# A change to a kernel

A Trainium2 kernel in raw Bass. Each change is traced through the code before it is run; then its result is given, and at the end why.

## The inputs

From the reference program:

~~~python
kernel_name = 'mk_gnn_resnorm_d2_gnn_r8_c708e9'
~~~

The reference program's inputs, by name, type and shape:

~~~text
x: float32 [12500, 128]
src: int32 [200000]
dst: int32 [200000]
edge_attr3_1x32: float32 [200000, 1, 32]
edge_type_5: int32 [200000]
edge_weight1: float32 [200000, 1]
L0_gnn_w1: float32 [640, 128]
L0_gnn_b1: float32 [640]
L0_gnn_g1: float32 [128]
L0_gnn_be1: float32 [128]
L0_gnn_w2: float32 [640, 128]
L0_gnn_b2: float32 [640]
L0_gnn_g2: float32 [128]
L0_gnn_be2: float32 [128]
L1_gnn_W_in: float32 [128, 128]
L1_gnn_Wf1: float32 [32, 128]
L1_gnn_bf1: float32 [128]
L1_gnn_Wf2: float32 [128, 128]
L1_gnn_bf2: float32 [128]
L1_gnn_Wo1: float32 [128, 128]
L1_gnn_bo1: float32 [128]
L1_gnn_Wo2: float32 [128, 128]
L1_gnn_bo2: float32 [128]
~~~

## The kernel

This version passes the check below. Parts that the changes do not touch are left out, as marked.

~~~python
import numpy as np
import concourse.bass as bass
from concourse import mybir
from contextlib import ExitStack
N, E, D, T, RBF = 12500, 200000, 128, 5, 32
EPS = 1e-5
P = 128
TD = T * D
WINDOW = 128
GROUP_TILES = 4
GROUP_EDGES = GROUP_TILES * P
HALF_TILES = 2 * GROUP_TILES
# ... lines 13 to 43 left out
ROW = D + 16
# ... lines 45 to 75 left out
def gnn_program(nc, dram, out):
# ... lines 77 to 80 left out
    with ctx:
        def sb(name, shape, dt=f32):
            return ctx.enter_context(nc.sbuf_tensor(name, shape, dt))
        def pb(name, shape):
            return ctx.enter_context(nc.psum_tensor(name, shape, f32))
        def sem(name):
            return ctx.enter_context(nc.semaphore(name))
        table = [nc.dram_tensor(f"messages_{i}", (NPAD, TD), f32).ap() for i in range(2)]
        node_rows = nc.dram_tensor("node_rows", (NPAD, D), f32).ap()
        htable = nc.dram_tensor("h_in", (NBUF, D), f32).ap()
# ... lines 91 to 103 left out
        span_bc = sb("span_bc", [P, GROUPS], i32)
        flag_f = sb("flag_f", [P, 1])
        flag_i = sb("flag_i", [P, 1], i32)
        edge_rows = sb("edge_rows", [P, 2 * HALF_TILES * ROW])
        onehot = sb("onehot", [P, 2, HALF_TILES, WINDOW])
        work = sb("work", [P, 10 * WIDE])
        x_onehot = sb("x_onehot", [P, GROUP_TILES, WIDE])
        x_rem = sb("x_rem", [P, GROUP_TILES])
        h_stage = sb("h_stage", [P, 2, P])
        ones_d = sb("ones_d", [P, P])
        iota_f = sb("iota_f", [P, WIDE])
        part_i = sb("part_i", [P, 1], i32)
        part_f = sb("part_f", [P, 1])
        w_types = [sb(f"w_types_{i}", [P, TD]) for i in range(2)]
        b_types = [sb(f"b_types_{i}", [P, TD]) for i in range(2)]
        gamma = [sb(f"gamma_{i}", [P, 1]) for i in range(2)]
        beta = [sb(f"beta_{i}", [P, 1]) for i in range(2)]
        w_in = sb("w_in", [P, D])
# ... lines 122 to 128 stand in the diff
        bias_rows, filter_rows = (sb(name, [3, D], bf16) for name in ("bias_rows", "filter_rows"))
        ones_rows = sb("ones_rows", [3, P], bf16)
        cut_stage = sb("cut_stage", [P, 2, HALF_TILES])
        wo1 = sb("wo1", [P, D])
        bo1 = sb("bo1", [P, 1])
        wo2 = sb("wo2", [P, D])
        src_high = sb("src_high", [P, COLS], bf16)
        earlier = sb("earlier", [P, P], bf16)
        ones_b = sb("ones_b", [P, P], bf16)
        first_place = sb("first_place", [P, PARTS, HOT])
        block_end = sb("block_end", [P, PARTS])
        block_end_i = sb("block_end_i", [P, 1], i32)
        beyond_blocks = sb("beyond_blocks", [P, 1])
        bn_mv = sb("bn_mv", [P, 2])
        bn_scale = sb("bn_scale", [P, 1])
        bn_shift = sb("bn_shift", [P, 1])
        bn_tmp = sb("bn_tmp", [P, 2])
        eps_col = sb("eps_col", [P, 1])
# ... lines 147 to 154 left out
        half_cols = HALF_TILES * D
# ... lines 156 to 175 left out
        abs_z, relu_z, log_z, soft = (stage5[:, a] for a in range(4))
        soft_halves = [stage5[:, 3], stage5[:, 2]]
# ... lines 178 to 218 left out
        ps_b = [banks[:, (4 + i) * WIDE:(5 + i) * WIDE] for i in range(4)]
        ps_z = [ps_a[0][:, j * WIDE:(j + 1) * WIDE] for j in range(2)]
        ps_w = [ps_a[1][:, j * WIDE:(j + 1) * WIDE] for j in range(2)]
        sum_banks = [(ps_b[0], ps_b[1], ps_b[3], ps_a[0][:, WIDE:2 * WIDE]), 2 * (ps_b[3], ps_a[0][:, WIDE:2 * WIDE])]
        ps_sums = [[[bank[:, j * WINDOW:(j + 1) * WINDOW] for j in range(2)] for bank in of_pass] for of_pass in sum_banks]
        lanes = ps_a[2].rearrange("p (j n) -> p j n", j=2)[:, :, 0:HOT]
        ps_extra = ps_b[2]
        ps_node_rows = ps_w
        ps_raw, ps_raw_turned = ps_a[1][:, 0:TD], ps_a[1][:, WIDE + 2 * P:WIDE + 3 * P]
        raw_biased = ps_raw.rearrange("p (t d) -> p t d", t=T)
        ps_raw_sums = [ps_b[2][:, (2 + j) * WINDOW:(3 + j) * WINDOW] for j in range(2)]
        ps_counts = [bank[:, 0:HOT] for bank in ps_b[2:4] + [ps_a[0][:, WIDE:2 * WIDE]]]
        ps_before = [bank[:, 0:HOT] for bank in ps_b[0:2] + [ps_a[0][:, 0:WIDE]]]
        ps_steps = [ps_b[2][:, start:start + n] for start, n in zip(STEP_STARTS[:-1], STEPS_KEPT)] + [ps_b[3][:, 0:STEPS_KEPT[-1]]]
        ps_seg = [ps_b[2][:, 0:P], ps_b[0][:, 0:P], ps_b[1][:, 0:P], ps_w[1][:, 0:P], ps_w[0][:, 0:P]]
        beside_bank = [0, 1, 2, 0]
        ps_h, ps_c = ps_b[0:2], ps_b[2:4]
        ps_mean, ps_hrows, ps_xrows = ps_w[0], ps_w[1], ps_b[2]
# ... lines 237 to 248 stand in the diff
        s_row_ready = [sem(f"rows_ready_{i}") for i in range(2)]
        s_row_out = [sem(f"rows_out_{q}") for q in range(SLOTS)]
        s_clear = sem("acc_cleared")
        s_gather = [[sem(f"gathered_{h}_{j}") for j in range(2)] for h in range(GATHER_SLOTS)]
        s_onehot = [sem(f"onehot_ready_{i}") for i in range(2)]
        s_agg = [sem(f"agg_ready_{i}") for i in range(2)]
        s_acc = [sem(f"acc_done_{i}") for i in range(2)]
        s_xoh = [sem(f"extra_onehot_{i}") for i in range(3)]
        s_xagg = [sem(f"extra_agg_{i}") for i in range(3)]
        s_node_turned, s_node_staged, s_node_out = (sem(n) for n in ("node_rows_turned", "node_rows_staged", "node_rows_out"))
        s_raw_in, s_raw_turned, s_raw_h, s_raw_mm = (sem(n) for n in (
            "raw_rows_in", "raw_turned", "raw_h_ready", "raw_transformed"))
        s_raw_biased, s_raw_picked, s_raw_rows, s_raw_hot, s_raw_agg, s_raw_acc = (sem(n) for n in (
            "raw_biased", "raw_picked", "raw_messages", "raw_onehot", "raw_agg", "raw_added"))
        s_xt_in = sem("x_chunk_in")
        s_y, s_mean, s_yc, s_sq, s_sd, s_rsd = (sem(n) for n in (
            "y_done", "mean_ready", "centred", "squares_summed", "sd_done", "sd_inverted"))
        s_rows, s_x1, s_hrow = sem("rows_turned"), sem("x1_done"), sem("h_rows_ready")
# ... lines 267 to 277 left out
        s_z, s_act, s_soft, s_w, s_msg = (sem(n) for n in (
# ... lines 279 to 291 left out
        SLOT2 = 2
# ... lines 293 to 297 left out
        RANGE_LINKS = 14
# ... lines 299 to 303 left out
        def gathers(p, slot, j, turn):
            missing = 0 if slot < GATHER_SLOTS - 1 else GROUP_TILES - LAST_TILES if j == 0 else GROUP_TILES
            done = (turn + (1 - first_turn(p, slot))) * GROUP_TILES - (missing if isinstance(turn, int) and turn == PAIRS - 1 else 0)
# ... lines 307 to 322 left out
        def _(sp):
# ... lines 324 to 327 left out
            for t, name in ((gamma[0], "g1"), (beta[0], "be1"), (w_types[0], "w1T"), (gamma[1], "g2"),
                            (beta[1], "be2"), (w_types[1], "w2T"), (w_in, "W_in"), (wf2, "Wf2"),
                            (bias, "bo2"), (filter_bias, "bf2"), (wo1, "Wo1"), (bo1, "bo1"), (wo2, "Wo2")):
# ... lines 331 to 333 left out
            sp.dma_start(bf1[:, :], dram["bf1"].rearrange("o d -> d o")).then_inc(s_const_in, 16)
            for t, name, n in ((b_types[0], "b1", TD), (b_types[1], "b2", TD)):
                sp.dma_start(t[:, :], dram[name].broadcast_to([P, n])).then_inc(s_const_in, 16)
            for t, name in ((type_tiles, "etype"), (src_idx[:, :], "src"), (dst_tiles, "dst"), (cutoff[:, :], "cutoff")):
                sp.dma_start(t, dram[name]).then_inc(s_edges_in, 16)
            def store_nodes(n, m, stage):
                blocks = min(4, BLOCKS - 4 * m)
                sp.wait_ge(s_node_staged, n + 1)
                sp.dma_start(node_rows[m * WIDE:m * WIDE + blocks * P, :].rearrange("(b p) n -> p b n", p=P),
                             stage[:, 0:blocks * P].rearrange("p (b n) -> p b n", b=blocks)).then_inc(s_node_out, 16)
            for m in range(CHUNKS):
                store_nodes(m, m, row_stages[m])
            dst_flat = dst_rows.rearrange("(o p) n -> o (p n)", o=1)
            for rnd in range(2):
                def store_messages(n, q):
                    sp.wait_ge(s_row_ready[rnd], n + (1 + SLOT3))
                    sp.dma_start(table[rnd][ds(n * P, P), :], out_rows[:, q, :]).then_inc(s_row_out[q], 16)
                with sp.Fori(0, TRANS_ITERS) as r:
                    for q in range(SLOTS):
                        store_messages(r * SLOTS + q, q)
                for n in range(TRANS_ITERS * SLOTS, BLOCKS):
                    store_messages(n, n % SLOTS)
                for q in range(SLOTS):
                    sp.wait_ge(s_row_out[q], rows_out(rnd, q))
                if rnd == 0:
                    sp.wait_ge(s_bias_split, 11)
                    for rows, parts in ((bias_rows, bias_parts), (filter_rows, filter_parts)):
                        for i in range(3):
                            sp.dma_start(rows[i:i + 1, :], parts[0:1, i, :]).then_inc(s_parts_in, 16)
                    for m in range(CHUNKS):
                        store_nodes(TURNED + m, m, y_row_stage)
            def load_attributes(h, half):
                sp.dma_start(f_sb[:, h, :], dram["attr"][ds(half * (2 * RBF), 2 * RBF), :]).then_inc(s_f_in[h], 16)
            def load_ends(h, half):
                sp.dma_start(dst_bc[:, h, :], dst_flat[0:1, ds(half * COLS_HALF, COLS_HALF)].broadcast_to([P, COLS_HALF])
                             ).then_inc(s_edge_in[h], 16)
            sp.wait_ge(s_range_out, 64)
            def load_x(m):
                sp.dma_start(x_in, dram["xT"][:, ds(m * WIDE, WIDE)]).then_inc(s_xt_in, 16)
            def store_chunk(m):
                sp.wait_ge(s_hrow, m + (1 + SLOT2))
                sp.dma_start(htable[ds(m * WIDE, WIDE), :].rearrange("(b p) n -> p b n", p=P),
                             h_rows.rearrange("p (b n) -> p b n", b=4)).then_inc(s_hout, 16)
                sp.wait_ge(s_x1, m + (1 + SLOT2))
                sp.dma_start(x1_rows[ds(m * P, P), :], x1_stage).then_inc(s_x1out, 16)
            load_x(0)
            sp.wait_ge(s_y, 1)
            load_x(1)
# ... lines 382 to 487 left out
            for m in range(CHUNKS + STORE_LAG):
                if m + 4 < CHUNKS:
                    sp.wait_ge(s_fy, m + (1 + SLOT2))
# ... lines 491 to 500 left out
        def _(pool):
# ... lines 502 to 523 left out
            pool.wait_ge(s_setup, RANGE_LINKS)
# ... lines 525 to 545 left out
            pool.wait_ge(s_setup, RANGE_LINKS + 2)
# ... lines 547 to 557 left out
            def scatter_rows(r, u):
                for h in range(2):
                    pool.wait_ge(s_tagged, r * 2 + (h + 1))
                    for j in range(2):
                        pool.wait_ge(s_msg, r * 4 + (2 * h + j + 1 + SLOT2))
# ... lines 563 to 571 left out
            def normalise(q):
                for b in range(4):
                    row, cols = q * 4 + b, y_rows[q][:, b * P:(b + 1) * P]
                    last = nc.gpsimd.tensor_scalar(cols, cols, ln_mv[:, row, 0:1], ln_rstd[:, row:row + 1],
                                                   ALU.subtract, ALU.mult)
# ... lines 577 to 587 left out
        def _(act):
# ... lines 589 to 593 left out
            for rnd in range(2):
                feat = buf_x if rnd == 0 else buf_a
                act.wait_ge(s_bn[rnd], N // BN_CHUNK + 1)
                nc.scalar.activation(bn_tmp[:, 0:1], bn_mv[:, 1:2], ACT.Sqrt, bias=eps_col[:, 0:1]).then_inc(s_bn_sd, 1)
                act.wait_ge(s_bn[rnd], N // BN_CHUNK + 5)
                def normalised(n, j):
                    act.wait_ge(s_mm_done[rnd], n + 1)
                    nc.scalar.activation(h_stage[:, j % 2, :], feat[:, ds(n * P, P)], ACT.Relu,
                                         bias=bn_shift[:, 0:1], scale=bn_scale[:, 0:1]).then_inc(s_h_ready[rnd], 1)
# ... lines 603 to 607 left out
                for t in range(RAW_ITERS[rnd] * ITER_TILES):
# ... lines 609 to 612 left out
                    nc.scalar.activation(h_stage[:, t % 2, :], ps_raw_turned, ACT.Relu,
                                         bias=bn_shift[:, 0:1], scale=bn_scale[:, 0:1]).then_inc(s_raw_h, 1)
# ... lines 615 to 621 left out
            def sum_squares(m, squared):
                act.wait_ge(s_rows, m + (1 + SLOT2))
                act.wait_ge(s_sd, m + SLOT2)
                for b in range(4):
                    tile = slice(b * P, (b + 1) * P)
                    nc.scalar.activation(squared[:, tile], ps_xrows[:, tile], ACT.Square,
                                         accum_out=square_sum[:, b:b + 1]).then_inc(s_sq, 1)
                act.wait_ge(s_sq, m * 4 + 4)
                act.wait_ge(s_rsd, m + SLOT2)
            def deviation(m):
                sum_squares(m, squares)
                nc.scalar.activation(sd, square_sum, ACT.Sqrt, scale=1.0 / D, bias=eps_col[:, 0:1]).then_inc(s_sd, 1)
            def last_deviation(m):
                sum_squares(m, soft_halves[1][:, 0, :])
                nc.scalar.activation(sd, square_sum, ACT.Ln, scale=1.0 / D, bias=eps_col[:, 0:1]).then_inc(s_sq, 1)
                act.wait_ge(s_sq, CHUNKS * 4 + 1)
                nc.scalar.activation(sd, sd, ACT.Exp, scale=0.5).then_inc(s_sd, 1)
            for m in turns(act, 0, CHUNKS_IN):
                deviation(m)
            def softplus_magnitudes(k):
                for j in range(2):
# ... lines 643 to 654 stand in the diff
                for h in range(2):
                    k, slot = r * 2 + h, r % 2 * 2 + h
                    act.wait_ge(s_cut, k + 4)
                    if r >= 2:
                        act.wait_ge(s_scat[slot], scattered(r // 2))
                    for j in range(2):
                        act.wait_ge(s_hexp, k * 2 + (j + 1))
                        for t in range(GROUP_TILES):
                            i = j * GROUP_TILES + t
                            last = nc.scalar.activation(msg_halves[slot][:, i, 0:D], ps_h[j][:, t * D:(t + 1) * D], ACT.Copy,
                                                        scale=cut_stage[:, h, i:i + 1])
                        last.then_inc(s_hcopy, 1)
                    softplus_magnitudes(k + 1)
                    softplus_logs(k + 1)
            nc.scalar.add_instruction(mybir.InstLoadActFuncSet(
                name=nc.get_next_instruction_name(), engine=mybir.EngineType.Activation, act_func_set_id=EXP_LN_SET))
            softplus_magnitudes(0)
            softplus_logs(0)
# ... lines 673 to 675 left out
            def out_softplus(m, s):
                act.wait_ge(s_fz, m + (1 + SLOT2))
                act.wait_ge(s_fact, m * 4 + 1)
                nc.scalar.activation(abs_z[:, s, :], ps_z[s], ACT.Abs, bias=bo1[:, 0:1]).then_inc(s_fact, 1)
                act.wait_ge(s_fsoft, m + 1)
                nc.scalar.activation(relu_z[:, s, :], ps_z[s], ACT.Relu, bias=bo1[:, 0:1]).then_inc(s_fact, 1)
                act.wait_ge(s_fact, m * 4 + 2)
                nc.scalar.activation(abs_z[:, s, :], abs_z[:, s, :], ACT.Exp, scale=-1.0).then_inc(s_fact, 1)
                act.wait_ge(s_fact, m * 4 + 4)
                nc.scalar.activation(log_z[:, s, :], abs_z[:, s, :], ACT.Ln, bias=half_col[:, 0:1],
                                     scale=0.5).then_inc(s_fact, 1)
            def inverse_deviation(steps, q, chunks):
# ... lines 688 to 690 left out
                nc.scalar.activation(ln_log[:, rows], ln_mv[:, rows, 1], ACT.Ln, bias=eps_col[:, 0:1]).then_inc(s_ln, 1)
# ... lines 692 to 707 left out
        def _(dve):
# ... lines 709 to 712 left out
            def link(ins):
                nonlocal chain_at
                chain_at += 1
                ins.then_inc(chain_sem, 1)
                dve.wait_ge(chain_sem, chain_at)
            begin_chain(s_setup)
# ... lines 719 to 728 left out
            link(nc.vector.tensor_scalar(limits[:, 0:1], limits[:, 2:3], float(WIDE), float(-WIDE * (CHUNK_ITERS - 1)),
                                         ALU.mult, ALU.add))
            link(nc.vector.tensor_scalar(limits[:, 1:2], limits[:, 2:3], float(N), float((CHUNKS_IN - 1) * WIDE - WINDOW),
                                         ALU.mult, ALU.add))
            link(nc.vector.tensor_scalar(off_f[:, 0, :], range_i[:, 0, :], limits[:, 0:1], float(N), ALU.is_lt, ALU.mult))
            link(nc.vector.tensor_scalar(off_f[:, 1, :], range_i[:, 0, :], limits[:, 1:2], float(N), ALU.is_gt, ALU.mult))
            link(nc.vector.tensor_tensor(off_f[:, 0, :], off_f[:, 0, :], off_f[:, 1, :], ALU.max))
            link(nc.vector.tensor_tensor(range_i[:, 1, :], range_f[:, 1, :], off_f[:, 0, :], ALU.max))
            link(nc.vector.memset(eps_col[:, :], EPS))
            def set_up():
                begin_chain(s_setup, RANGE_LINKS + 1)
                dve.wait_ge(s_edges_in, 64)
                link(nc.vector.scalar_tensor_tensor(out=msg_idx[:, :], in0=src_idx[:, :], scalar=float(T), in1=type_tiles,
                                                    op0=ALU.mult, op1=ALU.add))
                dve.wait_ge(s_range_back, 48)
                link(nc.vector.tensor_tensor(dst_local[:, 0:TILES].rearrange("p (g t) -> p g t", t=GROUP_TILES),
                                             dst_tiles[:, 0:TILES].rearrange("p (g t) -> p g t", t=GROUP_TILES),
                                             base_bc[:, :].unsqueeze(2).broadcast_to([P, GROUPS, GROUP_TILES]),
                                             ALU.subtract))
                link(nc.vector.tensor_scalar(src_split, src_idx[:, :], 7, None, ALU.arith_shift_right))
                link(nc.vector.tensor_copy(src_high[:, :], src_split))
                full, rest = divmod(E, P)
                if rest:
                    link(nc.vector.memset(dst_local[rest:P, full:full + 1], -1.0))
                link(nc.vector.memset(dst_local[:, -(-E // P):COLS], -1.0))
# ... lines 754 to 760 stand in the diff
                link(nc.vector.memset(ones_b[:, :], 1.0))
                link(nc.vector.tensor_scalar(earlier[:, :], iota_f[:, 0:P], part_f[:, 0:1], None, ALU.is_gt))
                link(nc.vector.tensor_scalar(beyond_blocks[:, :], part_f[:, :], float(BLOCKS), float(2 * STEPS),
                                             ALU.is_ge, ALU.mult))
                link(nc.vector.memset(first_place[:, :, :], 0.0))
                link(nc.vector.memset(base_row[0:1, GROUPS:GROUPS + 4], 0))
                link(nc.vector.scalar_tensor_tensor(out=raw_type, in0=src_idx[:, 0:RAW_TILES], scalar=float(-T),
                                                    in1=msg_idx[:, 0:RAW_TILES], op0=ALU.mult, op1=ALU.add))
                for t in range(T):
# ... lines 770 to 777 stand in the diff
                        if i < 2:
                            link(nc.vector.tensor_tensor(rest, rest, parts[0:1, i, :], ALU.subtract))
                return nc.vector.value_load(flag_i[0:1, 0:1], min_val=0, max_val=1)
            def node_stats(rnd, feat, c):
                nc.vector.bn_stats(bn_raw[rnd][:, ds(c, 1), :].rearrange("p o s -> p (o s)"),
                                   feat[:, ds(c * BN_CHUNK, BN_CHUNK)]).then_inc(s_bn[rnd], 1)
            def batch_norm(rnd):
                begin_chain(s_bn[rnd], N // BN_CHUNK)
                dve.wait_ge(s_bn[rnd], N // BN_CHUNK)
                link(nc.vector.bn_aggr(bn_mv[:, :], bn_cols[rnd]))
                dve.wait_ge(s_bn_sd, rnd + 1)
                dve.wait_ge(s_const_in, CONSTANTS * 16)
                link(nc.vector.reciprocal(bn_tmp[:, 1:2], bn_tmp[:, 0:1]))
                link(nc.vector.tensor_tensor(bn_scale[:, :], gamma[rnd][:, :], bn_tmp[:, 1:2], ALU.mult))
                link(nc.vector.tensor_tensor(bn_tmp[:, 1:2], bn_scale[:, :], bn_mv[:, 0:1], ALU.mult))
                link(nc.vector.tensor_tensor(bn_shift[:, :], beta[rnd][:, :], bn_tmp[:, 1:2], ALU.subtract))
                if rnd == 1:
                    keep_counts()
            def message_rows(rnd):
                def add_bias(n, q, stored):
                    dve.wait_ge(s_mm_done[rnd], n + (1 + SLOT2))
                    dve.wait_ge(s_row_out[q], rows_out(rnd, q, stored))
                    nc.vector.tensor_tensor(out_rows[:, q, :], ps_a[q % 3][:, 0:TD], b_types[rnd][:, :],
                                            ALU.add).then_inc(s_row_ready[rnd], 1)
# ... lines 802 to 819 left out
            def count_lanes(k, h, j, i):
                dve.wait_ge(s_hot, k + 1)
                dve.wait_ge(s_count, k * 2 + (j + 1))
                nc.vector.tensor_tensor(lane_counts[:, i, :], lane_counts[:, i, :], high_hot[:, h, j, :], ALU.add
# ... lines 824 to 828 left out
            def pair_lanes(k, h, i):
                dve.wait_ge(s_hot, k + (2 * ITERS + 2))
                dve.wait_ge(s_passed, k + (i + 1))
                nc.vector.tensor_tensor(lanes[:, 1, :], lanes[:, 0, :], high_hot[:, h, 0, :], ALU.add).then_inc(s_paired, 1)
            def pick_places(k, h):
                dve.wait_ge(s_paired, k + 1)
                dve.wait_ge(s_placed, k + SLOT2)
                nc.vector.tensor_tensor(picked, lanes, high_hot[:, h, :, :], ALU.mult).then_inc(s_picked, 1)
            def pass_lanes(k, h):
                dve.wait_ge(s_picked, k + 1)
                nc.vector.tensor_tensor(lanes[:, 0, :], lanes[:, 1, :], high_hot[:, h, 1, :], ALU.add).then_inc(s_passed, 1)
            def add_places(k, h):
                dve.wait_ge(s_picked, k + 1)
                dve.wait_ge(s_placed_out, k + 1)
                nc.vector.tensor_reduce(place_stage[:, h, :].rearrange("p (j t) -> p j t", j=2),
                                        picked.rearrange("p j (t n) -> p j t n", t=GROUP_TILES), AX.X,
                                        ALU.add).then_inc(s_placed, 1)
            def keep_places(it, h, k):
                dve.wait_ge(s_placed, k + (1 + SLOT2))
# ... lines 848 to 856 left out
            def first_places():
                begin_chain(s_first, 2 * PARTS)
                by_tile, by_block = "p (t n) -> p n t", "p (n t) -> p n t"
                for i in range(PARTS):
                    link(nc.vector.tensor_tensor_scan(block_ends, block_counts[i], block_counts[i], 0.0, ALU.add, ALU.max))
                    lane = first_place[:, i, :].rearrange(by_tile, t=GROUP_TILES)
                    link(nc.vector.scalar_tensor_tensor(
                        out=lane, in0=block_ends.rearrange(by_block, t=GROUP_TILES),
                        scalar=float(sum(GROUPS_IN[:i]) * GROUP_EDGES), in1=lane, op0=ALU.add, op1=ALU.add))
                    link(nc.vector.tensor_tensor(lane, lane, block_counts[i].rearrange(by_block, t=GROUP_TILES),
                                                 ALU.subtract))
                    link(nc.vector.tensor_tensor(
                        end_column, block_ends.rearrange("p (n t) -> p t n", t=GROUP_TILES)[:, GROUP_TILES - 1, :],
                        ident[:, 0:HIGH], ALU.mult))
                    end = block_end[:, i:i + 1]
                    link(nc.vector.tensor_reduce(end, end_column, AX.X, ALU.add))
# ... lines 873 to 875 left out
                    link(nc.vector.scalar_tensor_tensor(out=end, in0=end, scalar=1.0, in1=part_f[:, :],
                                                        op0=ALU.add, op1=ALU.add))
                    link(nc.vector.tensor_tensor(end, end, beyond_blocks[:, :], ALU.add))
# ... lines 879 to 883 left out
            def step_table():
                begin_chain(s_table)
                dve.wait_ge(s_steps, PARTS)
                for i, (n, first) in enumerate(zip(STEPS_KEPT, STEP_STARTS)):
                    at, group = window_at[:, first:first + n], step_group[0:1, first:first + n]
                    link(nc.vector.tensor_scalar(at, ps_steps[i], float(P), float(NPAD - P), ALU.mult, ALU.min))
                    link(nc.vector.tensor_copy(step_column[0:1, first:first + n], at[0:1, :]))
                    link(nc.vector.scalar_tensor_tensor(out=group, in0=ps_steps[i][0:1, :], scalar=-1.0,
                                                        in1=iota_f[0:1, 0:n], op0=ALU.mult, op1=ALU.add))
                    link(nc.vector.tensor_scalar(group, group, float(GROUP_EDGES), float((GROUPS_IN[i] - 1) * GROUP_EDGES),
                                                 ALU.mult, ALU.min))
                    if i:
                        link(nc.vector.tensor_scalar(group, group, float(sum(GROUPS_IN[:i]) * GROUP_EDGES), None, ALU.add))
                    if i < PARTS - 1:
                        link(nc.vector.memset(window_at[:, first + STEPS_IN[i]:first + n], FAR))
            def accumulate(p, acc, r, h, j, bases, slot):
# ... lines 900 to 903 left out
                nc.vector.tensor_tensor(at, at, ps_sums[p][slot][j], ALU.add).then_inc(s_acc[p], 1)
            def beyond_window(p, acc, r, h):
                for j in range(2):
# ... lines 907 to 909 left out
                    nc.vector.tensor_tensor(x_rem[:, :], cols,
                                            base_bc[:, ds(g, 1)].broadcast_to([P, GROUP_TILES]), ALU.add)
                    nc.vector.drain()
                    nc.vector.tensor_scalar(x_rem[:, :], x_rem[:, :], 1.0, None, ALU.add)
                    nc.vector.drain()
                    nc.vector.scalar_tensor_tensor(out=x_rem[:, :], in0=cols, scalar=float(WINDOW),
                                                   in1=x_rem[:, :], op0=ALU.is_ge, op1=ALU.mult)
                    nc.vector.drain()
                    nc.vector.tensor_scalar(x_rem[:, :], x_rem[:, :], -1.0, None, ALU.add)
                    with dve.Fori(0, WIDE_STEPS) as b:
# ... lines 920 to 926 left out
                        nc.vector.tensor_scalar(x_rem[:, :], x_rem[:, :], float(-WIDE), None, ALU.add)
                        dve.wait_ge(s_xagg[p], step + 1)
                        at = acc[:, ds(b * WIDE, WIDE)]
                        nc.vector.tensor_tensor(at, at, ps_extra[:, :], ALU.add)
# ... lines 931 to 935 left out
            def y_chunk(m):
                dve.wait_ge(s_xt_in, m * 16 + 16)
                chunk = buf_x[:, ds(m * WIDE, WIDE)]
                nc.vector.scalar_tensor_tensor(out=chunk, in0=x_in, scalar=2.0, in1=chunk, op0=ALU.mult,
                                               op1=ALU.add).then_inc(s_y, 1)
            def centre(m):
                dve.wait_ge(s_mean, m + 1)
                dve.wait_ge(s_rows, m + SLOT2)
                nc.vector.tensor_tensor(centred, buf_x[:, ds(m * WIDE, WIDE)], ps_mean, ALU.subtract).then_inc(s_yc, 1)
            def scale_rows(m):
                dve.wait_ge(s_yc, m + (1 + SLOT2))
                dve.wait_ge(s_sd, m + (1 + SLOT2))
                nc.vector.reciprocal(rstd, sd).then_inc(s_rsd, 1)
                dve.wait_ge(s_rsd, m + (1 + SLOT2))
                dve.wait_ge(s_rows, m + (1 + SLOT2))
                dve.wait_ge(s_hout, m * 16 + 16)
                blocks = "p (b n) -> p b n"
                by_row = rstd.unsqueeze(2).broadcast_to([P, 4, D])
                nc.vector.tensor_tensor(h_rows.rearrange(blocks, b=4), ps_hrows.rearrange(blocks, b=4), by_row,
                                        ALU.mult).then_inc(s_hrow, 1)
                dve.wait_ge(s_x1out, m * 16 + 16)
                nc.vector.tensor_tensor(x1_stage.rearrange(blocks, b=4), ps_xrows.rearrange(blocks, b=4), by_row,
                                        ALU.mult).then_inc(s_x1, 1)
# ... lines 959 to 981 left out
            def bias_raw(p, t):
# ... lines 983 to 986 left out
                nc.vector.tensor_tensor(raw_biased, raw_biased,
                                        b_types[p][:, :].rearrange("p (t d) -> p t d", t=T), ALU.add).then_inc(s_raw_biased, 1)
            def pick_raw(p, t):
# ... lines 990 to 994 left out
                nc.vector.tensor_tensor(raw_picked, raw_biased, mask.unsqueeze(2).broadcast_to([P, T, D]),
                                        ALU.mult).then_inc(s_raw_picked, 1)
            def message_raw(p, t):
                dve.wait_ge(s_raw_picked, RAW_BEFORE[p] + t + 1)
                nc.vector.tensor_reduce(raw_rows[p][:, t, :], raw_picked.rearrange("p t d -> p d t"), AX.X, ALU.add
# ... lines 1000 to 1009 left out
            def accumulate_raw(p, acc, half, added):
# ... lines 1011 to 1016 left out
                for j in range(2):
# ... lines 1018 to 1020 left out
                    nc.vector.tensor_tensor(at, at, ps_raw_sums[j], ALU.add).then_inc(s_raw_acc, 1)
# ... lines 1022 to 1034 left out
            def round_half(p, acc, r, u, h, i, bases, beyond):
# ... lines 1036 to 1060 left out
                closing = isinstance(r, int) and r == ITERS - 1 and h == 1
# ... lines 1062 to 1158 left out
                    (count_beyond, rank_beyond)[p]()
                with dve.Else():
                    (count_round, rank_round)[p]()
            for c in range(N // BN_CHUNK):
                if c % (X_COLS // BN_CHUNK) == 0:
                    dve.wait_ge(s_x_in[c * BN_CHUNK // X_COLS], 16)
                node_stats(0, buf_x, c)
            batch_norm(0)
            message_rows(0)
            flag = set_up()
            for q in range(SLOTS):
                dve.wait_ge(s_row_out[q], rows_out(0, q))
            round_pass(0)
            dve.wait_ge(s_acc[0], GROUPS - 1 - 4 * RAW_ITERS[0] + SUMS)
            node_stats(1, buf_a, CHUNKS_IN)
            batch_norm(1)
            message_rows(1)
            first_places()
# ... lines 1177 to 1185 stand in the diff
                    nc.vector.tensor_tensor(spread[:, h, j * WIDE:(j + 1) * WIDE], dst_bc[:, h, j * WIDE:(j + 1) * WIDE],
                                            ps_part.broadcast_to([P, WIDE]), ALU.is_equal).then_inc(s_spread, 1)
            def stage_cutoff(it, h):
                nc.vector.tensor_copy(cut_stage[:, h, :],
                                      cutoff[:, ds(it * ITER_TILES + h * HALF_TILES, HALF_TILES)]).then_inc(s_cut, 1)
            def spread_beyond(r, h):
                with dve.Fori(0, 2) as j:
                    g = r * 4 + 2 * h + j
                    dst = dst_bc[:, h, ds(j * WIDE, WIDE)]
                    nc.vector.drain()
                    nc.vector.tensor_scalar(x_rem[:, 0:1], base_bc[:, ds(g, 1)], 1.0, None, ALU.add)
                    nc.vector.drain()
                    nc.vector.tensor_scalar(x_onehot[:, 0, :], dst, x_rem[:, 0:1], None, ALU.add)
                    nc.vector.drain()
                    nc.vector.scalar_tensor_tensor(out=x_dst, in0=dst, scalar=float(WINDOW), in1=x_onehot[:, 0, :],
                                                   op0=ALU.is_ge, op1=ALU.mult)
                    nc.vector.drain()
                    nc.vector.tensor_scalar(x_dst, x_dst, -1.0, None, ALU.add)
                    with dve.Fori(0, BLOCKS) as b:
# ... lines 1205 to 1209 left out
                        nc.vector.tensor_scalar(x_dst, x_dst, float(-P), None, ALU.add)
                        dve.wait_ge(s_xagg[2], step + 2)
                    nc.vector.drain()
            def step_onehot(k, q, loaded):
# ... lines 1214 to 1216 left out
                nc.vector.scalar_tensor_tensor(
                    out=step_hot[q % HOT_SLOTS], in0=rows_in[:, q, :, D:D + 1].broadcast_to(shape),
# ... lines 1219 to 1224 left out
            def add_segment(k, q, column, bank):
                dve.wait_ge(s_seg, k + (1 + STEP_SLOTS))
                dve.wait_ge(s_added, k + SLOT2)
                at = buf_x[:, ds(column, P)]
                nc.vector.tensor_tensor(at, at, ps_seg[bank], ALU.add).then_inc(s_added, 1)
            def convolution_step(r, u, uses, beyond, adding=False):
                for h in range(2):
# ... lines 1232 to 1250 left out
                    dve.wait_ge(s_hcopy, k * 2 + SLOT2)
# ... lines 1252 to 1254 left out
                    nc.vector.tensor_copy(messages[:, :, D],
                                          src_idx[:, ds(r * ITER_TILES + h * HALF_TILES, HALF_TILES)]).then_inc(s_tagged, 1)
                    for j in range(2):
                        rows = messages[:, j * GROUP_TILES:(j + 1) * GROUP_TILES, 0:D]
                        dve.wait_ge(s_hcopy, k * 2 + (j + 1 + SLOT2))
                        dve.wait_ge(s_w, k * 2 + (j + 1))
                        nc.vector.tensor_tensor(rows, ps_w[j].rearrange("p (t n) -> p t n", n=D), rows,
                                                ALU.mult).then_inc(s_msg, 1)
# ... lines 1263 to 1276 left out
            for c in (edge_rows, buf_a[:, MSG_COLS:MSG_COLS + 2 * HALF_TILES * ROW]):
                nc.vector.memset(c.rearrange("p (t n) -> p t n", n=ROW)[:, :, D:ROW], 0.0).then_inc(s_cut, 1)
# ... lines 1279 to 1281 left out
            dve.wait_ge(s_placed_out, 2 * ITERS + SLOT2)
# ... lines 1283 to 1323 left out
            def out_soft(m, s):
                dve.wait_ge(s_fact, m * 4 + 5)
                nc.vector.tensor_tensor(soft[:, s, :], log_z[:, s, :], relu_z[:, s, :], ALU.add).then_inc(s_fsoft, 1)
            def add_x1(m, q, loaded, stored):
                dve.wait_ge(s_fo, m + (1 + SLOT2))
                dve.wait_ge(s_x1_in[q % 4], loaded)
                dve.wait_ge(s_fin_out[q], stored)
                nc.vector.tensor_tensor(y_rows[q], ps_w[q % 2], x1_in[:, q % 4, :], ALU.add).then_inc(s_fy, 1)
            def row_statistics(m, q):
                dve.wait_ge(s_fy, m + (1 + SLOT2))
# ... lines 1334 to 1345 left out
            def normalise(m):
                dve.wait_ge(s_ln, m // 2 * 2 + 2)
                for b in range(4):
                    row, cols = m % OUT_SLOTS * 4 + b, y_rows[m % OUT_SLOTS][:, b * P:(b + 1) * P]
                    last = nc.vector.tensor_scalar(cols, cols, ln_mv[:, row, 0:1], ln_rstd[:, row:row + 1],
                                                   ALU.subtract, ALU.mult)
# ... lines 1352 to 1363 left out
        def _(pe):
            for rnd in range(2):
                pe.sem_inc(s_mm_done[rnd], SLOT2)
# ... lines 1367 to 1369 left out
            for s in [s_hout, s_x1out] + s_row_out + s_fin_out:
                pe.sem_inc(s, 16)
            for s in (s_yc, s_sd, s_rsd, s_rows, s_x1, s_hrow, s_soft, s_fsoft, s_msg, s_hcopy,
                      s_fz, s_fo, s_fy, s_added, s_placed, s_placed_out):
                pe.sem_inc(s, SLOT2)
            for s in (s_act, s_fact, s_xagg[2], s_count, s_cut):
                pe.sem_inc(s, 1)
            pe.sem_inc(s_seg, STEP_SLOTS)
            def turn_nodes(n, m, feat):
                blocks = range(4 * m, min(4 * m + 4, BLOCKS))
                if n >= 2:
                    pe.wait_ge(s_node_staged, n - 1)
                for b in blocks:
                    last = nc.tensor.transpose(ps_node_rows[n % 2][:, (b % 4) * P:(b % 4 + 1) * P], feat[:, b * P:(b + 1) * P],
                                               ident[:, :])
                last.then_inc(s_node_turned, 1)
            pe.wait_ge(s_setup, 3)
            for m in range(CHUNKS):
                last_column = min(4 * m * P + WIDE, N) - 1
# ... lines 1389 to 1395 stand in the diff
                    pe.wait_ge(s_row_ready[rnd], n + 1)
                    if rnd == 1 and j in (0, 2):
                        pe.wait_ge(s_first, 2 if j == 0 else 2 * PARTS)
                    nc.tensor.matmul(ps_a[j % 3][:, 0:WIDE], h_stage[:, j % 2, :], w_types[rnd][:, 0:WIDE],
                                     start=True, stop=True)
                    nc.tensor.matmul(ps_a[j % 3][:, WIDE:TD], h_stage[:, j % 2, :], w_types[rnd][:, WIDE:TD],
                                     start=True, stop=True).then_inc(s_mm_done[rnd], 1)
                with pe.Fori(0, TRANS_ITERS) as r:
                    for j in range(SLOTS):
                        transform_block(r * SLOTS + j, j)
                for n in range(TRANS_ITERS * SLOTS, BLOCKS):
                    transform_block(n, n)
            def turn_raw(p, t):
                n = RAW_BEFORE[p] + t
                pe.wait_ge(s_raw_in, 16 * (RAW_BEFORE[p] + RAW_ITERS[p] * ITER_TILES))
                if n:
                    pe.wait_ge(s_raw_h, n)
                    pe.wait_ge(s_raw_picked, n)
                nc.tensor.transpose(ps_raw_turned, raw_rows[p][:, t, :], ident[:, :]).then_inc(s_raw_turned, 1)
# ... lines 1415 to 1448 left out
            def aggregate(p, r2, u, h, beyond, between=None):
                r = r2 * 2 + u
                raw = None if beyond else raw_tile(p, r * 2 + h)
                closing = isinstance(r2, int) and r2 == PAIRS - 1 and 2 * u + h == GATHER_SLOTS - 1
# ... lines 1453 to 1482 left out
            def mean(m):
                pe.wait_ge(s_y, m + 1)
                pe.wait_ge(s_yc, m + SLOT2)
                nc.tensor.matmul(ps_mean, ones_d[:, :], buf_x[:, ds(m * WIDE, WIDE)], start=True, stop=True
                                 ).then_inc(s_mean, 1)
            def rows(m):
                pe.wait_ge(s_yc, m + (1 + SLOT2))
                pe.wait_ge(s_hrow, m + SLOT2)
                pe.wait_ge(s_x1, m + SLOT2)
# ... lines 1492 to 1524 left out
                    pe.wait_ge(s_bn[1], CHUNKS_IN)
                for m in range(0 if beyond else CHUNKS - 1, CHUNKS):
                    turn_nodes(TURNED + m, m, buf_a)
                for i in range(PARTS):
                    nc.tensor.matmul(ps_counts[i], ones_b[:, :], lane_counts[:, i, :], start=True, stop=True)
                    nc.tensor.matmul(ps_before[i], earlier[:, :], lane_counts[:, i, :], start=True, stop=True
                                     ).then_inc(s_closed, 1)
            def rank_beyond():
                raw_beyond(1)
                round_loop(1, RAW_ITERS[1], ITERS, True)
                with pe.Fori(0, CHUNKS_IN) as m:
                    mean(m)
                    rows(m)
            def rank_round():
                round_loop(1, RAW_ITERS[1], CHUNK_ITERS, False)
                for r2 in turns(pe, CHUNK_ITERS // 2, PAIRS):
                    for u in range(2):
                        aggregate(1, r2, u, 0, False, lambda: mean(r2 * 2 + (u - CHUNK_ITERS)))
                        aggregate(1, r2, u, 1, False, lambda: rows(r2 * 2 + (u - CHUNK_ITERS)))
            for rnd in range(2):
                transform(rnd)
                if rnd == 0:
                    pe.wait_ge(s_setup, RANGE_LINKS + 30)
                    pe.wait_ge(s_parts_in, 96)
                    flag = nc.tensor.value_load(flag_i[0:1, 0:1], min_val=0, max_val=1)
                with pe.If(flag > 0):
                    if rnd == 0:
                        count_round(True)
                    else:
                        rank_beyond()
                with pe.Else():
                    if rnd == 0:
                        count_round(False)
                    else:
                        rank_round()
# ... lines 1560 to 1566 stand in the diff
                        rows = slice(j * RBF, (j + 1) * RBF)
                        last = nc.tensor.matmul(ps_z[j][:, cols], wf1[rows, :], f_sb[rows, h, cols], start=True, stop=True)
                        if part:
                            last.then_inc(s_z, 1)
            pe.wait_ge(s_placed, 2 * ITERS + SLOT2)
            filter_in(0, 0, 16)
            rows(CHUNKS_IN)
            def sum_segment(k, q, bank, added=None):
                pe.wait_ge(s_step_hot, k + 1)
                if added is not None:
                    pe.wait_ge(s_added, added)
                for t in range(GROUP_TILES):
                    last = nc.tensor.matmul(ps_seg[bank], rows_in[:, q, t, 0:D], step_hot[q % HOT_SLOTS][:, t, :],
                                            start=(t == 0), stop=(t == GROUP_TILES - 1))
                last.then_inc(s_seg, 1)
            def beyond_block(k, j, b):
                step = (k * 2 + j) * BLOCKS + b
                pe.wait_ge(s_xh_in, step * 16 + 16)
                pe.wait_ge(s_xoh[2], step + 1)
# ... lines 1586 to 1589 left out
            def convolution_step(r, beyond, adding):
                for h in range(2):
# ... lines 1592 to 1594 left out
                    for j in range(2):
# ... lines 1596 to 1598 left out
                        if adding:
                            pe.wait_ge(s_added, first + (SLOT2 - 1))
# ... lines 1601 to 1611 left out
                    for j in range(2):
                        pe.wait_ge(s_msg, k * 2 + (j + 1))
                        if isinstance(r, int) and k == 0:
                            pe.wait_ge(s_hrow, CHUNKS + SLOT2)
                        nc.tensor.matmul(ps_w[j], ones_rows[:, :], filter_rows[:, :].unsqueeze(1).broadcast_to([3, 4, D]),
                                         start=True, stop=False)
                        pe.wait_ge(s_soft, k * 2 + (j + 1 + SLOT2))
                        for t in range(GROUP_TILES):
                            tile = slice(t * P, (t + 1) * P)
                            last = nc.tensor.matmul(ps_w[j][:, tile], soft_halves[h][:, j, tile], wf2[:, :],
                                                    start=False, stop=(t == GROUP_TILES - 1))
                        last.then_inc(s_w, 1)
                    if adding:
                        sum_segment(first, 4 * h, beside_bank[0], first + SLOT2)
                        for i in (1, 2):
                            pe.wait_ge(s_hcopy, k * 2 + (i + SLOT2))
                            sum_segment(first + i, 4 * h + i, beside_bank[i])
                        sum_segment(first + 3, 4 * h + 3, beside_bank[3], first + (1 + SLOT2))
# ... lines 1630 to 1645 left out
            pe.wait_ge(s_msg, 4 * ITERS + SLOT2)
# ... lines 1647 to 1651 left out
            pe.wait_ge(s_added, STEPS + SLOT2)
            def out_z(m, s):
                pe.wait_ge(s_fsoft, m + 1)
                nc.tensor.matmul(ps_z[s], wo1[:, :], buf_x[:, ds(m * WIDE, WIDE)], start=True, stop=True).then_inc(s_fz, 1)
            def out_rows_sum(m, s):
                pe.wait_ge(s_fy, m + 1)
                nc.tensor.matmul(ps_w[s], ones_rows[:, :], bias_rows[:, :].unsqueeze(1).broadcast_to([3, 4, D]),
                                 start=True, stop=False)
                pe.wait_ge(s_fsoft, m + (1 + SLOT2))
# ... lines 1661 to 1674 left out
def kernel(**inputs):
# ... lines 1676 to 1693 left out
    for i in (1, 2):
        arrays[f"w{i}T"] = np.ascontiguousarray(np.asarray(inputs[f"L0_gnn_w{i}"]).T)
        arrays[f"b{i}"] = np.asarray(inputs[f"L0_gnn_b{i}"]).reshape(1, TD)
        arrays[f"g{i}"] = np.asarray(inputs[f"L0_gnn_g{i}"]).reshape(D, 1)
        arrays[f"be{i}"] = np.asarray(inputs[f"L0_gnn_be{i}"]).reshape(D, 1)
    for name in ("W_in", "Wf1", "Wf2", "Wo1", "Wo2"):
        arrays[name] = np.asarray(inputs[f"L1_gnn_{name}"])
    for name, shape in (("bf1", (1, D)), ("bo1", (D, 1)), ("bf2", (1, D)), ("bo2", (1, D))):
# ... lines 1702 to 1705 left out
    out = nc.dram_tensor("out", (NBUF, D), mybir.dt.float32, kind="ExternalOutput").ap()
# ... lines 1707 to 1709 left out
~~~

## The check

Each version is built for the chip and then run in the instruction-level simulator with its race detector on. The run must end, and the outputs must be finite and agree with the reference within bounds. A version can fail by a data race, a semaphore race, a deadlock, NaN or inf, wrong values, a read of memory that it has not written, or a refusal by the build. The simulator fills memory that was never written with NaN and refuses most reads of bytes that still belong to an earlier tile.

## Change 1, to the kernel above

~~~diff
--- before.py
+++ after.py
@@ -122,7 +122,6 @@
         ident = sb("ident", [P, P])
         wf1 = sb("wf1", [2 * RBF, D])
         bf1 = sb("bf1", [P, 1])
-        bf1_below = sb("bf1_below", [P, 1])
         wf2 = sb("wf2", [P, D])
         bias, filter_bias = (sb(name, [1, D]) for name in ("bias", "filter_bias"))
         bias_parts, filter_parts = (sb(name, [1, 3, D], bf16) for name in ("bias_parts", "filter_parts"))
@@ -237,12 +236,11 @@
         ps_iota = ps_a[0][:, 0:WINDOW]
         ps_step_iota = ps_b[3][:, WIDE - P:WIDE]
         ps_part = ps_b[3][:, WIDE - P - 1:WIDE - P]
-        ps_bias = ps_b[2][0:1, 0:D]
         s_range_in, s_edges_in, s_const_in = sem("range_in"), sem("edges_in"), sem("const_in")
         s_x_in = [sem(f"x_in_{i}") for i in range(X_PARTS)]
         s_iota, s_setup = sem("iota_made"), sem("setup_step")
         s_range_out, s_range_back = sem("range_and_short_rows_stored"), sem("range_back")
-        s_parts_in, s_bias_split, s_bias_passed = sem("bias_rows_in"), sem("bias_split"), sem("first_bias_through_second_filter")
+        s_parts_in, s_bias_split = sem("bias_rows_in"), sem("bias_split")
         s_bn, s_bn_sd = [sem(f"bn_step_{i}") for i in range(2)], sem("bn_sd")
         s_h_ready = [sem(f"h_ready_{i}") for i in range(2)]
         s_mm_done = [sem(f"transform_done_{i}") for i in range(2)]
@@ -643,12 +641,15 @@
                     act.wait_ge(s_z, k * 2 + (j + 1))
                     act.wait_ge(s_soft, k * 2 + (j + 1))
                     nc.scalar.activation(abs_z[:, j, :], ps_z[j], ACT.Abs, bias=bf1[:, 0:1]).then_inc(s_act, 1)
+                    if k >= 2:
+                        act.wait_ge(s_w, k * 2 + (j - 3))
+                    nc.scalar.activation(soft_halves[k % 2][:, j, :], ps_z[j], ACT.Relu, bias=bf1[:, 0:1]).then_inc(s_act, 1)
             def softplus_logs(k):
                 for j in range(2):
-                    act.wait_ge(s_act, k * 6 + (2 + j))
+                    act.wait_ge(s_act, k * 8 + (2 + 2 * j))
                     nc.scalar.activation(abs_z[:, j, :], abs_z[:, j, :], ACT.Exp, scale=-1.0).then_inc(s_act, 1)
                 for j in range(2):
-                    act.wait_ge(s_act, k * 6 + (4 + j))
+                    act.wait_ge(s_act, k * 8 + (6 + j))
                     nc.scalar.activation(abs_z[:, j, :], abs_z[:, j, :], ACT.Ln, bias=half_col[:, 0:1],
                                          scale=0.5).then_inc(s_act, 1)
             def convolution_step(r):
@@ -754,7 +755,6 @@
                 link(nc.vector.tensor_reduce(flag_f[:, :], span_bc[:, :], AX.X, ALU.max))
                 link(nc.vector.tensor_scalar(flag_i[:, :], flag_f[:, :], float(WINDOW), None, ALU.is_ge))
                 link(nc.vector.memset(half_col[:, :], 0.5))
-                link(nc.vector.tensor_scalar(bf1_below[:, :], bf1[:, :], -1.0, None, ALU.mult))
                 link(nc.vector.memset(zero_col[:, :], 0.0))
                 link(nc.vector.memset(ones_d[:, :], 1.0 / D))
                 link(nc.vector.memset(ones_rows[:, :], 1.0))
@@ -770,8 +770,6 @@
                     for masks, types in zip(raw_masks, (raw_type[:, 0:masks_apart], raw_type[:, masks_apart:RAW_TILES])):
                         link(nc.vector.tensor_scalar(masks[:, :, t], types, float(t), None, ALU.is_equal))
                 begin_chain(s_bias_split)
-                dve.wait_ge(s_bias_passed, 1)
-                link(nc.vector.tensor_tensor(filter_bias[:, :], filter_bias[:, :], ps_bias, ALU.add))
                 for rest, parts in ((bias[:, :], bias_parts), (filter_bias[:, :], filter_parts)):
                     for i in range(3):
                         link(nc.vector.tensor_copy(parts[0:1, i, :], rest))
@@ -1177,9 +1175,8 @@
             round_pass(1)
             def soft_half(k, h):
                 for j in range(2):
-                    dve.wait_ge(s_act, k * 6 + (6 + j))
-                    nc.vector.scalar_tensor_tensor(out=soft_halves[h][:, j, :], in0=ps_z[j], scalar=bf1_below[:, 0:1],
-                                                   in1=abs_z[:, j, :], op0=ALU.max, op1=ALU.add).then_inc(s_soft, 1)
+                    dve.wait_ge(s_act, k * 8 + (8 + j))
+                    nc.vector.tensor_tensor(soft_halves[h][:, j, :], soft_halves[h][:, j, :], abs_z[:, j, :], ALU.add).then_inc(s_soft, 1)
             def spread_half(it, h):
                 dve.wait_ge(s_edge_in[h], it * 16 + 16)
                 for j in range(2):
@@ -1389,7 +1386,6 @@
                 pe.wait_ge(s_x_in[last_column // X_COLS], 16)
                 turn_nodes(m, m, buf_x)
             pe.wait_ge(s_const_in, CONSTANTS * 16)
-            nc.tensor.matmul(ps_bias, bf1[:, :], wf2[:, :], start=True, stop=True).then_inc(s_bias_passed, 1)
             def transform(rnd):
                 def transform_block(n, j):
                     pe.wait_ge(s_h_ready[rnd], n + 1)
@@ -1560,7 +1556,8 @@
             mean(CHUNKS_IN)
             def filter_in(k, h, f_count):
                 pe.wait_ge(s_f_in[h], f_count)
-                pe.wait_ge(s_soft, k * 2 + SLOT2)
+                if not isinstance(k, int) or k:
+                    pe.wait_ge(s_act, k * 8 - 3)
                 for part in range(2):
                     cols = slice(part * WIDE // 2, (part + 1) * WIDE // 2)
                     for j in range(2):
~~~

### Trace

1. Hunks in order.
- 122: SBUF `bf1_below` removed.
- 237: view `ps_bias` (bank `ps_b[2]`) and semaphore `s_bias_passed` removed.
- 643, ACT: `softplus_magnitudes` gains a Relu of `ps_z[j]` into `soft_halves[k % 2]`, a wait on `s_w` and one more `s_act` increment per j. The thresholds go from 6 to 8 per k.
- 754, DVE `set_up`: one `link` on `s_setup` (the `bf1_below` product) removed.
- 770, DVE: the wait on `s_bias_passed` and one `link` on `s_bias_split` removed.
- 1177, DVE `soft_half`: becomes a sum of two SBUF tiles, with thresholds at 8 per k.
- 1389, PE: the matmul of `bf1` with `wf2` removed.
- 1560, PE `filter_in`: waits `s_act >= k*8-3` in place of `s_soft`.

2. Arithmetic meaning. Before, soft was `max(z, -b) + log`, which is `relu(z+b) - b + log`, and the missing b was passed through `wf2` into `filter_bias`. Now ACT forms `relu(z+b)` directly and `filter_bias` is left uncorrected. The two forms agree, so removing the bias matmul together with its addition is consistent.

3. Removed names. Do any printed lines still use `bf1_below`, `ps_bias` or `s_bias_passed`? All printed uses lie in removed lines. `s_bias_passed` had one increment (the removed matmul) and one wait (removed), so that pair goes together.

4. `s_act` values. The PE adds 1 at the start. For k=0: Abs j0 gives 2, Relu j0 gives 3, Abs j1 gives 4, Relu j1 gives 5, Exp gives 6 and 7, Ln gives 8 and 9.
- Exp j waits 2+2j, that is 2 and 4, which are the Abs results.
- Ln j waits 6+j, the Exp results.
- `soft_half` waits 8+j, the Ln results.
- For k=5 all of these shift by 40, and eight increments per k hold.
- All eight come from the one ACT queue, which the Trainium skill's page on TensorE calls strict FIFO. The new thresholds match the increments.

5. `ps_z` reuse. `filter_in(k)` for k >= 1 waits `8k-3`, which equals `8(k-1)+5`, the Relu j1 of k-1. This is the last reader of `ps_z`, since DVE no longer reads it. For k=0 the wait is dropped; the old threshold was `SLOT2` = 2, met by the initial increment of `s_soft`, so nothing is lost there.

6. `soft_halves[k % 2]` reuse. The last readers are the matmuls of `ps_w[j]` in half k-2. `s_w` is absent from the printed pre-increments, so half k-2, group j gives `2(k-2)+j+1 = 2k+j-3`. That is exactly the wait `k*2 + (j - 3)`. For k=2, j=0 the wait is 1, the first `s_w` increment. The earlier write of `soft_halves[1][:, 0, :]` as Square output comes from ACT too, with an `s_sq` wait after it. `k >= 2` stays a Python test, since the caller already tests `r >= 2` on the same r. This place closes.

7. DVE sum. Both inputs start at partition 0 in SBUF, so there is no start-quadrant mismatch. The Ln wait at 8+j lies above the Relu value 3 or 5, so both inputs have landed. Legal and ordered.

8. The chain on `s_setup`. Does a removed link leave a fixed threshold behind? The PE has `pe.wait_ge(s_setup, RANGE_LINKS + 30)` after `transform(0)`, and no hunk changes it. `begin_chain(s_setup, RANGE_LINKS + 1)` starts the count. Links before the change:
- `msg_idx` 1, `dst_local` 2, `src_split` 3, `src_high` 4.
- E = 200000 = 1562*128 + 64, so rest = 64 and its memset is 5; the tail memset is 6.
- `flag_f` 7, `flag_i` 8, `half_col` 9, `bf1_below` 10, `zero_col` 11, `ones_d` 12, `ones_rows` 13.
- `ones_b` 14, `earlier` 15, `beyond_blocks` 16, `first_place` 17, `base_row` 18, `raw_type` 19.
- The mask loop, T=5 times 2 (taking `raw_masks` as a pair, matched to the two-element tuple): 20 to 29.
The last value was RANGE_LINKS + 1 + 29 = RANGE_LINKS + 30, which is the PE's threshold exactly. Now there are 28 links and the last value is RANGE_LINKS + 29. The PE's wait is one short.

9. Could another increment fill it? Each link waits for its own exact count, so a further increment during the chain would already upset the passing version. The one link before this chain that is not a range link, the memset of `eps_col`, is covered by the `+ 1`. The lines left out could hold a later increment, but the passing count closes exactly without one. DVE's next stage, `round_pass(0)`, needs PE results that come only after this wait.

10. The chain on `s_bias_split`. `begin_chain(s_bias_split)` starts at 0. Before: one link for the `ps_bias` addition, then for each of two rows three copies and two subtractions, so 1 + 2*5 = 11. SP has `sp.wait_ge(s_bias_split, 11)`, unchanged. Now the links give 10. SP stops there after its round 0 message stores and never issues the six DMAs into `bias_rows` and `filter_rows`. So `s_parts_in` never reaches 96, and the PE's `pe.wait_ge(s_parts_in, 96)` could not pass even if step 8's wait did.

11. Order of failure. Both stalls come at the end of round 0's transform, before any `filter_in`, `softplus_magnitudes` or `soft_half` result matters. Dropping one `s_setup` link shifts no printed Pool wait: RANGE_LINKS and RANGE_LINKS + 2 are met by links before the removed one. No new unordered access precedes the stall: the removed matmul only read constants and wrote `ps_b[2]`.

12. Weighing. The softplus rewrite itself is sound in its counts. Two fixed thresholds, `s_bias_split` at 11 and `s_setup` at RANGE_LINKS + 30, are each left one above what their chains now reach. The SP shortage is certain on every schedule by printed lines, and the PE shortage agrees with it. The forecast is a hang: SP and PE wait for ever, and the other engines wait behind them.

Verdict before the run: it deadlocks (chance of passing: 3 in 100).

### Result

The version deadlocked.

~~~text
DeadlockException: Deadlock detected!
simulate(): machine quiescent with 7 timeline(s) still parked — deadlock:
  The program has branches, so an instruction said to be still to come may never run.
  Core 0: PE is stuck at I-71527 (EventSemaphore, just before kernel.py:1545): setup_step (Sem109) is 43 and must be >= 44. Everything found on this core that adds to it has run; DVE I-33940 (TensorScalarPtr, kernel.py:771) is the last in program order.
  Core 0: SP is stuck at I-216 (DMACopy, kernel.py:360): bias_split (Sem113) is 10 and must be >= 11. Everything found on this core that adds to it has run; DVE I-33960 (TensorCopy, kernel.py:775) is the last in program order.
  Core 0: DVE is stuck at I-38025 (EventSemaphore, just before kernel.py:902): agg_ready_0 (Sem140) is 0 and must be >= 1. PE I-72528 (Matmult, kernel.py:1470) would add 1, but comes 623 instructions after I-71527, where PE is stuck; 195 more instructions would add to it.
  Core 0: ACT is stuck at I-26698 (Activation, kernel.py:611): raw_turned (Sem154) is 0 and must be >= 1. PE I-71541 (Matmult, kernel.py:1410) would add 1, but comes 6 instructions after I-71527, where PE is stuck; 319 more instructions would add to it.
  Core 0: PL is stuck at I-11770 (RegisterMove, just before kernel.py:510): agg_ready_0 (Sem140) is 0 and must be >= 1. PE I-72528 (Matmult, kernel.py:1470) would add 1, but comes 623 instructions after I-71527, where PE is stuck; 195 more instructions would add to it.
~~~

## Trying a fix

Steps 8 and 10 found both shortages. `setup_step` stands at 43, `RANGE_LINKS + 29`, where PE asks for 44; `bias_split` stands at 10, where SP asks for 11. Each removed `link` left its fixed threshold behind, so each wait must drop by one.

~~~diff
--- before.py
+++ after.py
@@ -355,5 +355,5 @@
                     sp.wait_ge(s_row_out[q], rows_out(rnd, q))
                 if rnd == 0:
-                    sp.wait_ge(s_bias_split, 11)
+                    sp.wait_ge(s_bias_split, 10)
                     for rows, parts in ((bias_rows, bias_parts), (filter_rows, filter_parts)):
                         for i in range(3):
@@ -1541,5 +1541,5 @@
                 transform(rnd)
                 if rnd == 0:
-                    pe.wait_ge(s_setup, RANGE_LINKS + 30)
+                    pe.wait_ge(s_setup, RANGE_LINKS + 29)
                     pe.wait_ge(s_parts_in, 96)
                     flag = nc.tensor.value_load(flag_i[0:1, 0:1], min_val=0, max_val=1)
~~~

Both waits then name the last link of their chains, so PE still waits for the whole chain and SP still stores finished parts; the six DMAs bring `s_parts_in` to 96. The `s_act` counts of eight per half agree. What remains is a fault hidden behind the hang: ACT now writes `soft_halves[0]` earlier than DVE did, and left-out lines may use those bytes or count `s_act` by six. A pass is likely. Chance of passing: 80 in 100.

The patched version passed the check.

The run confirms both lowered waits together, and with them the rewritten softplus for the simulated inputs; neither hunk was run alone, and the patched version was not run on a chip. The patch cures the fault: each wait again names the last link of its chain, with no order added and no part of the change given up. The forecast's worry about `soft_halves[0]` and `s_act` rested on left-out lines, and no such fault showed.

## Why change 1 failed

A wait for at least a count never passes when the count lies above the sum of all increments. That rule comes from the code and the message. Before the change each of the two thresholds equalled the last value of its chain, which left no slack for a removed link.

A chip would hang too (not run); the Trainium skill's page "Debugging Trainium Hangs" lists unsatisfiable semaphore waits as a usual cause.

The trace in hindsight. Steps 8 and 10 decided it, and their recounts hold.

Step 8 took `raw_masks` as a pair on a guess; the reported count bears it out. Step 9 could not exclude a later increment in left-out lines; the message names DVE I-33940 as the last in program order that adds to `setup_step`. Step 6 relied on `s_w` having no initial increment, with part of PE's opening left out. The first run hung before that code; the patched version keeps those waits unchanged and passed, which fits step 6 but does not show the left-out lines.

To carry over. When a change removes or adds an instruction in a chain where each link increments a semaphore, recount the chain and check every fixed threshold on its semaphore, even far from the edit: the count must still be reached, and must still name the link that the waiting engine needs or a later one.
